# A change to a kernel

A Trainium2 kernel in raw Bass. Each change is traced through the code before it is run; then its result is given, and at the end why.

## The inputs

From the reference program:

~~~python
kernel_name = 'mk_lm_tower_d2_tok_ids768_r4_8aaa90'
~~~

The reference program's inputs, by name, type and shape:

~~~text
x: int32 [8, 512]
L0_tok_wte: float32 [50257, 192]
L0_tok_W_proj: float32 [512, 192]
L0_tok_ln_w: float32 [192]
L0_tok_ln_b: float32 [192]
L0_tok_W_val: float32 [512, 192]
L0_tok_W_out: float32 [192, 512]
L0_tok_trace0: float32 [8, 64, 64]
L0_attn_W_qkv: float32 [192, 576]
L0_attn_W_proj: float32 [192, 192]
L0_attn_b_proj: float32 [192]
L0_attn_proj_mat: float32 [44, 16]
L0_ffn_phi: float32 [192, 64, 1]
L0_ffn_scale: float32 [1]
L0_ffn_w1: float32 [64, 192, 768]
L0_ffn_b1: float32 [64, 768]
L0_ffn_w2: float32 [64, 768, 192]
L0_ffn_b2: float32 [64, 192]
L1_attn_w_qkv: float32 [192, 576]
L1_attn_b_qkv: float32 [576]
L1_attn_w_proj: float32 [192, 192]
L1_attn_b_proj: float32 [192]
L1_ffn_ln1_g: float32 [192]
L1_ffn_ln1_b: float32 [192]
L1_ffn_qkv_w: float32 [192, 576]
L1_ffn_qkv_b: float32 [576]
L1_ffn_proj_w: float32 [192, 192]
L1_ffn_proj_b: float32 [192]
L1_ffn_ln2_g: float32 [192]
L1_ffn_ln2_b: float32 [192]
L1_ffn_gate_w: float32 [192, 8]
L1_ffn_w1: float32 [8, 192, 768]
L1_ffn_b1: float32 [8, 768]
L1_ffn_w2: float32 [8, 768, 192]
L1_ffn_b2: float32 [8, 192]
~~~

## The kernel

This version passes the check below. Parts that the changes do not touch are left out, as marked.

~~~python
import concourse.bass as bass
from concourse import mybir
F32 = mybir.dt.float32
BF16 = mybir.dt.bfloat16
I32 = mybir.dt.int32
U32 = mybir.dt.uint32
ALU = mybir.AluOpType
ACT = mybir.ActivationFunctionType
AX = mybir.AxisListType
RED = bass.bass_isa.ReduceOp
P = 128
B, S, D = 8, 512, 192
T = S // P
NT = B * T
DC = 96
NC = D // DC
TH, TD = 8, 64
NH, HD = 12, 16
NG, HG = 3, 4
NF = 44
NE, HID = 64, 768
NX = 8
KH = HID // P
MAGIC = 12582912.0
# ... lines 25 to 37 left out
GE, RING = 4, 3
EXPERT = HID + HH + KH * D
H_AT, X_AT, C_AT = 0, 24576, 49152
R_AT = C_AT + 6144
E_AT = R_AT + 8 * SLOT
END = 207872
class Cut:
    def __init__(self, arena, at, end):
        self.arena, self.at, self.end = arena, at, end
    def __call__(self, parts, shape, dt=F32):
# ... lines 48 to 65 left out
class Link:
    def __init__(self, eng, sem, base=0):
        self.eng, self.sem, self.base, self.n = eng, sem, base, 0
    def __call__(self, ins):
        self.n += 1
        ins.then_inc(self.sem, 1)
        self.eng.wait_ge(self.sem, self.base + self.n)
class Semaphores:
    def __init__(self):
        self.held = []
    def new(self, nc, name):
        self.held.append(nc.alloc_semaphore(name))
        return self.held[-1]
    def recycle(self, nc, keep):
        done = [s for s in self.held if s not in keep]
# ... lines 81 to 89 left out
            def _(pool):
                for a, b in runs:
                    pool.sem_clear(range(a, b))
# ... lines 93 to 96 left out
class Signal:
    def __init__(self, nc, name, per=1, credit=0):
        self.sem, self.per, self.credit = SEMS.new(nc, name), per, credit
    def start(self, eng):
        if self.credit:
            eng.sem_inc(self.sem, self.credit)
    def wait(self, eng, b, k):
        eng.wait_ge(self.sem, b * self.per + (k + self.credit))
# ... lines 105 to 115 left out
    m.arena_t = nc.alloc_sbuf_tensor("arena", [P, END // 4], F32)
    m.arena = m.arena_t.ap()
    m.ps = nc.alloc_psum_tensor("ps", [P, 8, 512], F32).ap()
    c = Cut(m.arena, C_AT, R_AT)
    m.H = Cut(m.arena, H_AT, X_AT)(P, [B, T, D])
# ... lines 121 to 131 left out
    m.small = c
# ... lines 133 to 137 left out
def embed_and_trace(nc, m, io):
# ... lines 139 to 152 left out
    ps = m.ps
    sem = lambda name: SEMS.new(nc, name)
# ... lines 155 to 160 left out
    s_cp, s_c, s_y, s_yc, s_u, s_uc, s_g, s_gc, s_t, s_tc = (sem(n) for n in (
        "c_ready", "c_copied", "yt_ready", "yt_copied", "update_ready", "trace_ready", "u_ready",
        "u_copied", "g_ready", "g_copied"))
    s_lk, s_h, s_hc, s_l3, s_sk = (sem(n) for n in (
        "embed_chain", "h_product", "h_stored", "embed_chain3", "embed_stats_chain"))
    with nc.Block(no_gpsimd_drain=True) as block:
        @block.sync
        def _(sp):
            sp.dma_start(idx, io.x.rearrange("b (p t) -> p b t", t=T)).then_inc(s_idx, 16)
            for dst, src in ((lnw, io.tok_ln_w.partition_broadcast(P)), (lnb, io.tok_ln_b.partition_broadcast(P))):
                sp.dma_start(dst, src).then_inc(s_lw, 16)
            for dst, src in ((WpT, io.tok_WpT.rearrange("(c p) n -> p c n", c=NC)),
                             (WvT, io.tok_WvT.rearrange("(c p) n -> p c n", c=NC)),
                             (WoT, io.tok_WoT.rearrange("(h p) n -> p h n", h=TH)),
                             (Wp, io.tok_W_proj.rearrange("(k p) n -> p k n", p=P)),
                             (tr0, io.tok_trace0T.rearrange("h q p -> q h p"))):
                sp.dma_start(dst, src).then_inc(s_w, 16)
# ... lines 178 to 198 left out
        def _(v):
# ... lines 200 to 244 left out
            with v.Fori(0, B // 2) as i:
                for j in range(2):
                    b = 2 * i + j
                    Hb = m.H[:, bass.ds(b, 1), :, :].rearrange("p o t d -> p (o t) d")
# ... lines 249 to 357 left out
        act.activation(work, var, ACT.Sqrt, bias=m.eps, scale=1.0 / D).then_inc(s_std, 1)
    return vector, scalar
def linear_attention(nc, m, io):
# ... lines 361 to 377 left out
    ps, xts = m.ps, io.la_xt
    sem = lambda name: SEMS.new(nc, name)
    S1 = lambda n, per=1, credit=1: Signal(nc, f"la_{n}", per, credit)
# ... lines 381 to 414 left out
        def _(act):
            ln_s(act)
        @block.tensor
        def _(pe):
            pe.wait_ge(s_w, 16 * 11)
            for s in range(2):
                for c in range(NC):
                    for half in range(2):
                        ins = pe.matmul(ps[0:DC, 4 * s + 2 * c + half, 0:FH],
                                        WT[:, 2 * s + half, c * DC:(c + 1) * DC], BD, start=True, stop=True)
            ins.then_inc(s_wx, 1)
        @block.vector
        def _(v):
            ln_v(v)
            v.wait_ge(s_w, 16 * 11)
            for s in range(2):
                v.tensor_copy(Wx[:, s, :, 0:D], W[:, :, s * D:(s + 1) * D])
            v.wait_ge(s_wx, 1)
            v.tensor_scalar(Wx[:, :, :, D:FW].rearrange("p s c (h f) -> p (s c) h f", h=2),
                            ps[0:DC, 0:8, 0:FH].rearrange("p (n h) f -> p n h f", h=2), 0.5, None,
                            ALU.mult).then_inc(s_wxc, 1)
            v.wait_ge(s_mask, 3)
    def products(pe, b, j, t, kind, free, done):
        free.wait(pe, b, t - 1)
        for at, w, bank, to in ((0, D + FH, 0, 0), (D + FH, FH, 1, D)):
# ... lines 440 to 454 left out
    with nc.Block(no_gpsimd_drain=True) as block:
# ... lines 456 to 487 left out
        def _(pool):
            pool.wait_ge(s_mx, 1)
            pool.partition_all_reduce(gmax, gmax, P, RED.max).then_inc(s_gm, 1)
# ... lines 491 to 503 left out
        def _(sp):
            with sp.Fori(0, B // 2) as i:
                for j in range(2):
                    b = 2 * i + j
                    xc.wait(sp, b, 1)
                    sp.dma_start(xts[bass.ds(b, 1)].rearrange("o p c s -> (o p) c s"), XTs[j]).then_inc(s_xs[j], 16)
            for j in range(2):
                sp.wait_ge(s_xs[j], 16 * (B // 2) + 1)
        @block.tensor
        def _(pe):
            xt.start(pe)
            kp.start(pe)
            def turn(b):
                xn.wait(pe, b, 1)
                xc.wait(pe, b, 0)
                for c in range(NC):
                    for t in range(T):
                        ins = pe.transpose(ps[0:DC, 4 + c, t * P:(t + 1) * P], XN[:, t, c * DC:(c + 1) * DC], m.ident)
                ins.then_inc(xt.sem, 1)
# ... lines 523 to 535 left out
    g3 = Cut(m.arena, g2.at, END)
# ... lines 537 to 541 left out
    with nc.Block(no_gpsimd_drain=True) as block:
        @block.sync
        def _(sp):
            with sp.Fori(0, B // 2) as i:
                for j in range(2):
                    b = 2 * i + j
                    prev(sp, vp, i, j)
                    sp.dma_start(XTs[j], xts[bass.ds(b, 1)].rearrange("o p c s -> (o p) c s")).then_inc(xl[j], 16)
# ... lines 550 to 605 left out
        def _(pe):
            for s in (vp, kv, kvt):
                s.start(pe)
            def turn(b):
                kvs.wait(pe, b, 1)
                kvb.wait(pe, b, 0)
                for a in range(6):
                    w = 6 * HW
                    ins = pe.transpose(ps[0:2 * NF, 6 + a // 3, a % 3 * w:(a % 3 + 1) * w],
                                       KVs[:, a // 3, a % 3 * 2 * NF:(a % 3 + 1) * 2 * NF], m.ident[0:w, 0:w])
                ins.then_inc(kvt.sem, 1)
# ... lines 617 to 651 left out
    with nc.Block(no_gpsimd_drain=True) as block:
        @block.sync
        def _(sp):
            with sp.Fori(0, B // 2) as i:
                for j in range(2):
                    b = 2 * i + j
                    prev(sp, qp, i, j)
                    sp.dma_start(XTs[j], xts[bass.ds(b, 1)].rearrange("o p c s -> (o p) c s")).then_inc(xq[j], 16)
                    prev(sp, num, i, j)
                    sp.dma_start(KX[j].rearrange("p w a k d -> p (w a k d)"),
                                 KVA[:, bass.ds(b, 1)].rearrange("p o w a k d -> p (o w a k d)")).then_inc(xq[j], 16)
        @block.vector
        def _(v):
# ... lines 665 to 667 left out
            def chain(b, link, t):
# ... lines 669 to 731 left out
        def _(pe):
            for s in (qp, qt, num, pr):
                s.start(pe)
            def turn(b, t):
                qe.wait(pe, b, t + 1)
                qc.wait(pe, b, t)
                for a in range(6):
                    ins = pe.transpose(ps[0:2 * NF, 4 + a // 3, a % 3 * P:(a % 3 + 1) * P],
                                       QD[t % 2][:, a * 2 * NF:(a + 1) * 2 * NF], m.ident)
                ins.then_inc(qt.sem, 1)
# ... lines 742 to 794 left out
def soft_moe(nc, m, io):
# ... lines 796 to 802 left out
    g3 = Cut(m.arena, m.small.at, R_AT)
    phi, phisq = g3(DC, [NC, NE]), g3(DC, [NC, NE])
    ones, pick = g3(DC, [DC]), g3(GE, [GE, 32])
# ... lines 806 to 811 left out
    g2.at = shared
    HG, HT = two(P, [HID]), two(P, [KH, P])
    YS = two(P, [D])
    scale = m.sc[0:DC, 2:3]
    r2, nrm = m.wk[1], m.wk[2]
    ps = m.ps
    sem = lambda name: SEMS.new(nc, name)
# ... lines 819 to 823 left out
        def _(sp):
            sp.dma_start(phi, io.sm_phi.rearrange("(c p) n o -> p c (n o)", c=NC)).then_inc(s_w, 16)
            sp.dma_start(scale, io.sm_scale.partition_broadcast(DC)).then_inc(s_w, 16)
            sp.dma_start(b2, io.sm_b2).then_inc(s_w, 16)
# ... lines 828 to 849 left out
        def _(act):
            ln_s(act)
            act.activation(nrm, m.var, ACT.Sqrt).then_inc(s_n, 1)
            act.wait_ge(s_sum, 1)
            act.activation(phisq[:, 0, :], ps[0:DC, 0, 0:NE], ACT.Sqrt).then_inc(s_nr, 1)
        @block.tensor
        def _(pe):
            pe.wait_ge(s_sq, 1)
            pe.wait_ge(s_ch, 1)
            for c in range(NC):
                ins = pe.matmul(ps[0:DC, 0, 0:NE], ones, phisq[:, c, :], start=(c == 0), stop=(c == NC - 1))
            ins.then_inc(s_sum, 1)
    S1 = lambda n: Signal(nc, f"sm_{n}", 1, 2)
# ... lines 863 to 867 left out
    mx, ex, ce, s_lk = S1("slot_max"), S1("dispatch_exp"), S1("combine_exp"), sem("sm_chain")
    def side_by_side(eng, steps, chain=None, links=0):
# ... lines 870 to 875 left out
    with nc.Block(no_gpsimd_drain=True) as block:
# ... lines 877 to 918 left out
        def _(act):
            for s in (xc, lc, ex, ce, ctc):
                s.start(act)
            def turned(b, j):
# ... lines 923 to 938 left out
        def _(pe):
            for s in (xt, lg, ln, dn, ct, xs):
                s.start(pe)
            def turn(b, j):
                xb.wait(pe, b, 1)
                dnc.wait(pe, b, -1)
                ctc.wait(pe, b, -1)
                for c in range(NC):
                    for t in range(T):
                        ins = pe.transpose(ps[0:DC, 4 * j + c, t * P:(t + 1) * P], XB[j][:, t, c * DC:(c + 1) * DC],
                                           m.ident)
                ins.then_inc(xt.sem, 1)
# ... lines 951 to 988 left out
        def _(sp):
            for g in range(RING):
                for part in range(2):
                    ring_load(sp, m, io, B1, g, part)
        @block.gpsimd
        def _(pool):
            pool.memset(pick, 0.0).then_inc(s_pick, 1)
            pool.wait_ge(s_pick, 1)
            pool.affine_select(out=pick, in_=pick, compare_op=ALU.not_equal, fill=1.0, base=0,
                               pattern=[[-1, GE], [0, 32]], channel_multiplier=1).then_inc(s_pick, 1)
            pool.wait_ge(s_pick, 2)
# ... lines 1000 to 1002 left out
    s_y = [nc.alloc_semaphore(f"sm_out_stored{j}") for j in range(2)]
    ysf = Signal(nc, "sm_out_buffer_free", 1, 2)
    s_ty = nc.alloc_semaphore("sm_out_loaded")
# ... lines 1006 to 1069 left out
        def _(sp):
            for g in range(RING, NGR):
                hp.wait(sp, g - RING, 1)
                ring_load(sp, m, io, B1, g, 0)
                yp.wait(sp, g - RING, 1)
                ring_load(sp, m, io, B1, g, 1)
# ... lines 1076 to 1087 left out
    s_b, cst, yo, hh = sem("sm_b2_added"), Signal(nc, "sm_combine_staged", 1, 2), \
        Signal(nc, "sm_mixed", 1, 2), Signal(nc, "sm_stream_updated", 1, 2)
    CS = [x[0:NE, 0, :] for x in XT]
    with nc.Block(no_gpsimd_drain=True) as block:
        @block.vector
        def _(v):
            hh.start(v)
            v.tensor_tensor(YB, YB, b2[:, None, :].to_broadcast([NE, B, D]), ALU.add).then_inc(s_b, 1)
# ... lines 1096 to 1105 left out
        def _(act):
            cst.start(act)
            with act.Fori(0, B // 2) as i:
                for j in range(2):
                    b = 2 * i + j
                    yo.wait(act, b, -1)
                    act.activation(CS[j], CT[:, b, :], ACT.Copy).then_inc(cst.sem, 1)
        @block.tensor
        def _(pe):
            yo.start(pe)
            pe.wait_ge(s_b, 1)
# ... lines 1117 to 1125 left out
def quantised_attention(nc, m, io):
    g2 = Cut(m.arena, R_AT, END)
    QF, KF = g2(P, [B, NG, S]), g2(P, [B, NG, S])
    VF = g2(P, [B, T, D])
    half = lambda a: a.rearrange("p b g s -> p b (g s)").bitcast(BF16)[:, :, NG * S:2 * NG * S].rearrange(
        "p b (g s) -> p b g s", g=NG)
    QI, KI = half(QF), half(KF)
    VI = VF.rearrange("p b t d -> p (b t d)").bitcast(BF16).rearrange(
        "p (b t h d) -> p b t h d", b=B, t=T, h=NH)
    WPb, bp, OQ = g2(P, [NG, D], BF16), g2(P, [D]), g2(P, [NG, S], BF16)
    TMP = g2(P, [NG * S])
    after = g2.at
# ... lines 1138 to 1144 stand in the diff
    s_qkv, c_exp, nci, pmax, s_p, s_o = (sc[:, n:n + 1] for n in range(22, 28))
    am3, scl3, inv3, s_out = (sc[:, n:n + 1] for n in range(28, 32))
    ps = m.ps
    sem = lambda name: SEMS.new(nc, name)
    ln_v, ln_s = layer_norm_constants(nc, m, "qa_ln")
# ... lines 1150 to 1155 stand in the diff
    with nc.Block(no_gpsimd_drain=True) as block:
        @block.sync
        def _(sp):
            sp.dma_start(Wf, io.qa_W.rearrange("(c p) n -> p c n", c=NC)).then_inc(s_w, 16)
            sp.dma_start(bv, io.qa_b[2 * D:3 * D].partition_broadcast(P)).then_inc(s_w, 16)
# ... lines 1161 to 1166 stand in the diff
                with nc.allow_non_contiguous_dma(reason="a few hundred bias words"):
                    sp.dma_start(BQ[rows], io.qa_b[0:2 * D].rearrange("(s j d) -> j d s", s=2 * NG, j=HG)[j]
                                 ).then_inc(s_w, 16)
# ... lines 1170 to 1175 stand in the diff
            pool.memset(am, 0.0).then_inc(s_z, 1)
            pool.wait_ge(s_am, 1)
            pool.partition_all_reduce(am, am, P, RED.max).then_inc(s_ar, 1)
        @block.vector
        def _(v):
            ln_v(v)
            with v.Fori(0, B) as b:
                for t in range(T):
                    v.tensor_scalar(m.X[:, b, t, :], m.H[:, b, t, :], m.mean[:, b, t:t + 1],
                                    m.rstd[:, b, t:t + 1], ALU.subtract, ALU.mult).then_inc(s_x, 1)
                v.wait_ge(s_x, T * b + T)
                v.tensor_reduce(AM[:, b, 0:1], m.X[:, b, :, :], AX.XY, ALU.max, apply_absolute_value=True
                                ).then_inc(s_mg, 1)
            l = Link(v, s_ch)
            v.wait_ge(s_w, 16 * (3 + 2 * HG))
# ... lines 1191 to 1199 left out
            l(v.tensor_scalar(Wf, Wf, inv[0:DC, 1:2], MAGIC, ALU.mult, ALU.add))
            v.tensor_scalar(WQ[:, :, :, 0:HD],
                            Wf[:, :, 0:2 * D].rearrange("p c (h d) -> p c h d", d=HD), MAGIC, None, ALU.subtract)
            v.tensor_scalar(WV, Wf[:, :, 2 * D:3 * D], MAGIC, None, ALU.subtract)
            l(v.tensor_scalar(WPf, WPf, inv[:, 2:3], MAGIC, ALU.mult, ALU.add))
            l(v.tensor_scalar(WPb, WPf, MAGIC, None, ALU.subtract))
        @block.scalar
        def _(act):
# ... lines 1208 to 1214 stand in the diff
        @block.scalar
        def _(act):
            for s in (tm, xc, ev):
                s.start(act)
            def scale(b):
                xq.wait(act, b, 0)
                act.activation(TMP[:, 0:T * D], batch_of(m.X, b).rearrange("p o t d -> p (o t d)"), ACT.Identity,
                               bias=magic, scale=inv[:, 0:1]).then_inc(tm.sem, 1)
            def turned(b, j):
                xt.wait(act, b, 1)
                vp.wait(act, b, -2)
# ... lines 1226 to 1232 stand in the diff
                                         ps[:, 1 + s, :], ACT.Identity, bias=BQ[:, s:s + 1], scale=s_qkv)
                ins.then_inc(ev.sem, 1)
            def batch(b, j, ahead):
                if ahead:
                    scale(b + 1)
                store(b, 0)
                if ahead:
                    turned(b + 1, 1 - j)
                store(b, 1)
            scale(0)
            turned(0, 0)
# ... lines 1244 to 1249 left out
        def _(v):
            xq.start(v)
            vd.start(v)
            def round_x(b):
                tm.wait(v, b, 1)
                xt.wait(v, b, 0)
                v.tensor_scalar(XQ, TMP[:, 0:T * D].rearrange("p (t d) -> p t d", t=T), MAGIC, None,
                                ALU.subtract).then_inc(xq.sem, 1)
            def batch(b, ahead):
# ... lines 1259 to 1266 left out
                ev.wait(v, b, 1)
# ... lines 1268 to 1272 left out
                ev.wait(v, b, 2)
# ... lines 1274 to 1280 left out
            v.tensor_reduce(am2, AM.rearrange("p b s -> p s b"), AX.X, ALU.max).then_inc(s_mx, 1)
# ... lines 1282 to 1289 left out
        def _(pool):
            pool.wait_ge(s_mx, 1)
            pool.partition_all_reduce(am2, am2, P, RED.max).then_inc(s_mr, 1)
        @block.tensor
        def _(pe):
            for s in (xt, qk, vp):
                s.start(pe)
            def turn(b):
                xq.wait(pe, b, 1)
                xc.wait(pe, b, 0)
                tb = ps[0:DC, 0, :].bitcast(BF16)
                for c in range(NC):
                    for t in range(T):
                        at = c * S + t * P
                        ins = pe.transpose(tb[:, at:at + P], XQ[:, t, c * DC:(c + 1) * DC], m.identb)
                ins.then_inc(xt.sem, 1)
            def values(b, j, u):
                vd.wait(pe, b, u)
                for t in range(2):
                    for c in range(NC):
                        ins = pe.matmul(ps[:, 7, t * D:(t + 1) * D],
                                        XQT[j][:, c, (2 * u + t) * P:(2 * u + t + 1) * P], WV[:, c, :],
                                        start=(c == 0), stop=(c == NC - 1))
# ... lines 1313 to 1328 stand in the diff
                for j in range(2):
# ... lines 1330 to 1386 stand in the diff
    sp1, nbs, ex = Signal(nc, "qa_scores", N1, N1 + 1), Signal(nc, "qa_row_max", N1, 4), \
        Signal(nc, "qa_row_sum", N1, 4)
    s_lk = sem("qa_pass1_chain")
    with nc.Block(no_gpsimd_drain=True) as block:
        @block.sync
        def _(sp):
# ... lines 1393 to 1395 left out
            with sp.Fori(0, B // 2) as i:
                for j in range(2):
                    b = 2 * i + j
                    for q in range(HG):
                        if q == 0:
                            prev(sp, sp1, i, j)
                            sp.wait_ge(s_qz, 2)
                        sp.dma_start(QM[j][32 * q:32 * q + 32].rearrange("p (g j) s -> p g j s", j=HG)[:, :, q, :],
                                     QI[32 * q:32 * q + 32, b, :, :]).then_inc(sg[j].sem, 16)
                    sp.dma_start(io.routed_in[bass.ds(b * region, region)].rearrange("(n p h) d -> p n (h d)", p=P, h=2),
                                 pad_rows[:, None, :].to_broadcast([P, PART, 2 * RW])).then_inc(m.padded, 16)
# ... lines 1407 to 1413 stand in the diff
                    sg[j].wait(pe, i, 16 * HG)
                    for n in range(N1):
                        h, u = n // 2, n % 2
                        ex.wait(pe, b, n - 3)
                        for t in (2 * u, 2 * u + 1):
                            ins = pe.matmul(ps[:, 2 * (n % 4) + t % 2, :], QM[j][:, h, t * P:(t + 1) * P],
                                            KI[:, b, h // HG, :], start=True, stop=True)
                        ins.then_inc(sp1.sem, 1)
        @block.vector
        def _(v):
            with v.Fori(0, B) as b:
                for n in range(N1):
                    h, u = n // 2, n % 2
# ... lines 1427 to 1432 stand in the diff
            for b in range(B):
                for n in range(N1):
                    pool.wait_ge(s_lk, b * N1 + (n + 1))
# ... lines 1436 to 1441 stand in the diff
            c_reg = act.alloc_register("qa_c_exp_rows")
            act.reg_load(c_reg, c_exp[0:1, :].bitcast(I32))
            for b in range(B):
                for n in range(N1):
                    h, u = n // 2, n % 2
                    nbs.wait(act, b, n + 1)
                    for t in (2 * u, 2 * u + 1):
                        bank = ps[:, 2 * (n % 4) + t % 2, :]
                        ins = act.activation(bank, bank, ACT.Exp, bias=nb[n % 4][:, t % 2:t % 2 + 1],
                                             scale=c_reg, accum_out=RS[:, b, t, at_head(h):at_head(h) + 1])
                    ins.then_inc(ex.sem, 1)
    g4 = Cut(m.arena, mark, END)
    BP = TMP[:, S:S + 3 * B * T * NH // 2].bitcast(BF16).rearrange("p (n h k) -> p n h k", h=NH, k=3)
# ... lines 1455 to 1474 stand in the diff
            v.wait_ge(s_ln, 1)
            l(v.scalar_tensor_tensor(out=W_, in0=W_, scalar=nci, in1=rows(MXq), op0=ALU.mult,
                                     op1=ALU.subtract))
            for k in range(3):
                l(v.tensor_copy(BP[:, :, :, k], W_))
                if k < 2:
                    l(v.tensor_tensor(W_, W_, BP[:, :, :, k], ALU.subtract))
            v.sem_inc(s_bp, 1)
# ... lines 1483 to 1492 stand in the diff
            act.activation(W_, rows(RS), ACT.Ln, scale=s_p).then_inc(s_ln, 1)
# ... lines 1494 to 1499 stand in the diff
            pe.wait_ge(s_a, 9)
            out = ps[0:3 * NH, 0:4, :].bitcast(BF16)
            for b in range(B):
                for t in range(T):
                    at = b % 2 * S + t * P
                    ins = pe.transpose(out[:, b // 2, at:at + P],
                                       BP[:, b * T + t, :, :].rearrange("p h k -> p (h k)"), m.identb)
                if b % 4 == 3:
                    ins.then_inc(s_bt, 1)
        @block.sync
        def _(sp):
# ... lines 1511 to 1520 stand in the diff
    OF, OM = QF, g5(P, [B, NG])
    NU = 2 * NH
    st, pe_, rd = Signal(nc, "qa_scores_turned", NU, 3), Signal(nc, "qa_exp", NU, 3), Signal(nc, "qa_p_rounded", NU, 3)
    av, of = Signal(nc, "qa_read_out", NU, NU + 1), Signal(nc, "qa_out_stored", NG, 2)
    s_om = sem("qa_out_max")
    with nc.Block(no_gpsimd_drain=True) as block:
        @block.sync
        def _(sp):
            with sp.Fori(1, B // 2) as i:
# ... lines 1530 to 1540 stand in the diff
            def scores(b, j, n):
                g, c, heads = unit(n)
                pe_.wait(pe, b, n - 2)
                for q, _, h in heads:
                    ins = pe.matmul(ps[:, 2 * (n % 3) + q, :], QM[j][:, h, c * P:(c + 1) * P],
                                    QI[:, bass.ds(b, 1), g, :].rearrange("p o s -> p (o s)"),
                                    start=True, stop=True)
                ins.then_inc(st.sem, 1)
            def batch(b, i, j, ahead):
                for n in range(NU):
# ... lines 1551 to 1553 left out
                    elif ahead:
                        if n + 2 == NU:
                            pe.wait_ge(km[1 - j], 16 * (HG + 1) * (i + j + 1))
# ... lines 1557 to 1564 left out
            pe.wait_ge(km[0], 16 * (HG + 1))
# ... lines 1566 to 1573 left out
        def _(act):
            pe_.start(act)
            c_reg = act.alloc_register("qa_c_exp_turned")
            act.reg_load(c_reg, c_exp[0:1, :].bitcast(I32))
            for b in range(B):
                for n in range(NU):
                    st.wait(act, b, n + 1)
                    rd.wait(act, b, n - 1)
                    act.activation(PF[n % 2], ps[:, 2 * (n % 3):2 * (n % 3) + 2, :].rearrange("p a s -> p (a s)"),
                                   ACT.Exp, scale=c_reg).then_inc(pe_.sem, 1)
        @block.vector
        def _(v):
            rd.start(v)
            of.start(v)
            def out(b, j, g):
                OFb = OF[:, bass.ds(b, 1), g, :].rearrange("p o s -> p (o s)")
                av.wait(v, b, 2 * HG * (g + 1))
# ... lines 1591 to 1605 left out
    s_e, s_f, s_g = sem("qa_final_chain"), sem("qa_final_max"), sem("qa_final_max_of_all")
# ... lines 1607 to 1609 left out
    with nc.Block(no_gpsimd_drain=True) as block:
        @block.gpsimd
        def _(pool):
            pool.wait_ge(s_f, 1)
            pool.partition_all_reduce(am3, am3, P, RED.max).then_inc(s_g, 1)
        @block.vector
        def _(v):
# ... lines 1617 to 1619 left out
            v.wait_ge(s_om, B * NG)
            v.tensor_reduce(am3, OM, AX.XY, ALU.max).then_inc(s_f, 1)
# ... lines 1622 to 1624 left out
            def round_out(b, j):
                to.wait(v, b, 1)
                pr.wait(v, b, -1)
                v.tensor_scalar(OQs[j], TMP.rearrange("p (g s) -> p g s", g=NG), MAGIC, None,
                                ALU.subtract).then_inc(oq.sem, 1)
            def add(b, j):
                Hb = m.H[:, bass.ds(b, 1), :, :].rearrange("p o t d -> p (o t) d")
                pr.wait(v, b, 1)
# ... lines 1633 to 1640 stand in the diff
            with v.Fori(0, B // 2 - 1) as i:
                for j in range(2):
                    round_out(2 * i + (j + 1), 1 - j)
                    add(2 * i + j, j)
            round_out(B - 1, 1)
# ... lines 1646 to 1648 left out
        def _(act):
            to.start(act)
            act.wait_ge(s_e, 3)
            with act.Fori(0, B) as b:
                oq.wait(act, b, 0)
                act.activation(TMP, OF[:, b, :, :].rearrange("p g s -> p (g s)"), ACT.Identity, bias=magic,
                               scale=inv3).then_inc(to.sem, 1)
# ... lines 1656 to 1668 left out
def prev(eng, signal, i, j):
    n = signal.per
    eng.wait_ge(signal.sem, n * (2 * i + j) + (signal.credit - n))
# ... lines 1672 to 1675 left out
def routed_attention(nc, m, io):
# ... lines 1677 to 1683 left out
    MB, before, allb = gx(P, [T + 1, NX], BF16), gx(P, [P], BF16), gx(P, [P], BF16)
# ... lines 1685 to 1695 left out
    Wp, bp = g2(P, [NG, D]), g2(P, [D])
# ... lines 1697 to 1703 left out
    BP, BT = g6(P, [B * T, 3, NH], BF16), g6(3 * NH, [B, S], BF16)
    M = MX.rearrange("p b t h -> p (b t) h")
    AHEAD = B - 2
    ps, ra = m.ps, m.wk[1]
    parts = io.ra_parts
    sem = lambda name: SEMS.new(nc, name)
# ... lines 1710 to 1712 left out
    with nc.Block(no_gpsimd_drain=True) as block:
        @block.sync
        def _(sp):
            sp.dma_start(W[0:DC], io.ra_W.rearrange("(c p) n -> p c n", c=NC)).then_inc(s_w, 16)
            sp.dma_start(W[DC:DC + 1, 0, :], io.ra_b[None, :]).then_inc(s_w, 16)
            sp.dma_start(bp, io.ra_bproj.partition_broadcast(P)).then_inc(s_w, 16)
# ... lines 1719 to 1727 left out
            for j in range(HG):
                sp.dma_start(Wp[32 * j:32 * j + HD], io.ra_Wproj.rearrange(
                    "(g j d) n -> j d g n", g=NG, j=HG)[j]).then_inc(s_w, 16)
        @block.gpsimd
        def _(pool):
            pool.memset(Wp, 0.0).then_inc(s_z, 1)
        @block.vector
        def _(v):
# ... lines 1736 to 1744 left out
            v.wait_ge(s_w, 16 * (5 + HG))
            v.memset(XT[DC:DC + 1, 0, :], 1.0)
        @block.scalar
        def _(act):
            ln_s(act)
            act.wait_ge(s_v4, 1)
            act.activation(m.wk[2], m.wk[2], ACT.Sqrt, bias=m.eps).then_inc(s_s4, 1)
    S1 = lambda n, per=1, credit=1: Signal(nc, f"ra_{n}", per, credit)
# ... lines 1753 to 1762 left out
    s_c, s_bt, s_bc = (sem(f"ra_shift_{n}") for n in ("parts", "turned", "copied"))
    def split_maxima(pool, b):
        rows = slice(b * T, (b + 1) * T)
        for k in range(3):
            pool.tensor_copy(BP[:, rows, k, :], M[:, rows, :]).then_inc(s_c, 1)
            pool.wait_ge(s_c, 5 * b + 2 * k + 1)
            if k < 2:
                pool.tensor_tensor(M[:, rows, :], M[:, rows, :], BP[:, rows, k, :], ALU.subtract).then_inc(s_c, 1)
                pool.wait_ge(s_c, 5 * b + 2 * k + 2)
    def turn_parts(pe, b, t, bank):
        at = b % 2 * S + t * P
# ... lines 1774 to 1777 left out
    def shift_rows(sp, b):
        for k in range(3):
            sp.dma_start(ST_[b % 2][0][KR + k:KR + k + 1, :, :], BT[NH * k:NH * k + NH, b, :]).then_inc(sl[b % 2], 16)
    def load_stacks(eng, b, j, done, sides=(0, 1)):
        one = slice(b, b + 1) if isinstance(b, int) else bass.ds(b, 1)
        for k in sides:
            for n, pair in enumerate(PAIRS):
                src = parts[one].rearrange("o k n f (j d) s -> (o k) n d (f j) s", d=HD)[k, pair[k]]
                eng.dma_start(ST_[j][k][HD * n:HD * n + HD, :, :], src).then_inc(done, 16)
    with nc.Block(no_gpsimd_drain=True) as block:
# ... lines 1788 to 1812 left out
        def _(act):
# ... lines 1814 to 1817 left out
            with act.Fori(0, B) as b:
                xt.wait(act, b, 1)
                for c in range(NC):
                    ins = act.activation(XT[0:DC, c, :], ps[0:DC, 4 + c, :], ACT.Identity, bias=gb[:, 1, c:c + 1],
                                         scale=gb[:, 0, c:c + 1])
# ... lines 1823 to 1883 left out
        def _(sp):
            with sp.Fori(0, B // 2) as i:
                for j in range(2):
                    b = 2 * i + j
                    for k in range(2):
                        p2.wait(sp, b, k + 1)
                        for n in range(3):
                            dst = parts[bass.ds(b, 1)].rearrange("o k n f c s -> (o k) n c f s")[k, n]
# ... lines 1892 to 1902 left out
        def _(pe):
            for s in (xt, qp, u1):
                s.start(pe)
            def turn(b, c):
                if c == 0:
                    xn.wait(pe, b, 1)
                    qc.wait(pe, b, 0)
                for t in range(T):
                    ins = pe.transpose(ps[0:DC, 4 + c, t * P:(t + 1) * P], XN[:, t, c * DC:(c + 1) * DC], m.ident)
                if c == NC - 1:
                    ins.then_inc(xt.sem, 1)
# ... lines 1914 to 1966 left out
    NS = NG * T
    st, ex, av = S1("scores_turned", 2 * NS, 2 * NS + 1), S1("exp", 2 * NS, 3), S1("read_out", NS, NS + 1)
# ... lines 1969 to 1971 left out
    SG = lambda n, per=1: Signal(nc, f"ra_gate_{n}", per, 0)
    gv, gr, xa, gt, gc, lp, lc, mk, rk, po = SG("var"), SG("rstd"), SG("rows_normed"), SG("rows_turned", 2), \
        SG("rows_turned_copied", 2), SG("logits"), SG("logits_copied"), SG("masks"), SG("ranks"), SG("places")
    s_gl, s_gb, s_ir, s_d, s_e, s_te = (sem(f"ra_gate_{n}") for n in (
        "chain", "rows_scaled", "return_rows_set", "gap", "gap_exp", "tile_tables"))
# ... lines 1977 to 1983 left out
    with nc.Block(no_gpsimd_drain=True) as block:
# ... lines 1985 to 2108 left out
        def _(act):
            ex.start(act)
            def turned_copy(p, c, bank):
                gt.wait(act, p, c + 1)
                lp.wait(act, p, 0)
                act.activation(XT2[:, c, :], ps[0:DC, bank, :], ACT.Identity, bias=gb2[:, 1, c:c + 1],
                               scale=gb2[:, 0, c:c + 1]).then_inc(gc.sem, 1)
# ... lines 2116 to 2129 left out
        def _(v):
# ... lines 2131 to 2134 left out
            chain, gate = Link(v, s_l3), Link(v, s_gl)
# ... lines 2136 to 2249 left out
        def _(pool):
# ... lines 2251 to 2253 left out
            def scale(p):
# ... lines 2255 to 2292 left out
    rows = io.routed_in.rearrange("(n p h) d -> n p h d", p=P, h=2)[bass.ds(at, 1)].rearrange("o p h d -> (o p) h d")
# ... lines 2294 to 2298 left out
def routed_experts(nc, m, io):
    ps, GT, WR, wl = m.ps, m.GT, m.WR, m.wl
    xd, yd = io.routed_in, io.routed_out
    sem = lambda name: SEMS.new(nc, name)
    w = m.after_rows
    two = lambda shape: [w(P, shape) for _ in range(2)]
    XM, XT, HT, YM = m.XM, two([2, TR]), two([KH, TR]), two([2, D])
# ... lines 2306 to 2326 left out
        def _(pool):
            yf.start(pool)
            for n in range(NTILE):
                j = n % 2
                yc.wait(pool, n, 1)
                for h in range(2):
                    pool.indirect_dma_start(yd, bass.IndirectOffsetOnAxis(ap=back[n % 4][:, h:h + 1], axis=0),
                                            YM[j][:, h, :], None).then_inc(m.ym[j], 16)
                pool.wait_ge(m.ym[j], 32 * (n // 2 + 1))
                pool.sem_inc(yf.sem, 1)
# ... lines 2337 to 2417 left out
    s_g = [nc.alloc_semaphore(f"re_rows_back{b}") for b in range(B)]
    s_a, s_f = sem("re_sum_chain"), sem("re_sum_ready")
    s_o = nc.alloc_semaphore("out_stored")
# ... lines 2421 to 2437 left out
        def _(sp):
            for b in range(B):
                for k in range(2):
                    at = (k * B + b) * S
                    sp.dma_start(Y[:, b, k, :, :], rows_of(yd[at:at + S])).then_inc(s_g[b], 16)
        @block.scalar
        def _(act):
            for b in range(B):
                act.wait_ge(s_f, b + 1)
                act.dma_start(rows_of(io.out[b]), m.H[:, b, :, :]).then_inc(s_o, 16)
            act.wait_ge(s_o, 16 * B)
def kernel_program(nc, io):
    io.sm_scratch = nc.dram_tensor("sm_scratch", [NE, B, D], F32).ap()
    io.la_xt = nc.dram_tensor("la_xt", [B, DC, NC, S], F32).ap()
    io.ra_parts = nc.dram_tensor("ra_parts", [B, 2, 3, NC, DC, S], BF16).ap()
# ... lines 2453 to 2506 left out
~~~

## The check

Each version is built for the chip and then run in the instruction-level simulator with its race detector on. The run must end, and the outputs must be finite and agree with the reference within bounds. A version can fail by a data race, a semaphore race, a deadlock, NaN or inf, wrong values, a read of memory that it has not written, or a refusal by the build. The simulator fills memory that was never written with NaN and refuses most reads of bytes that still belong to an earlier tile.

## Change 1, to the kernel above

~~~diff
--- before.py
+++ after.py
@@ -1138,7 +1138,8 @@
     XQ, XQT = g2(P, [T, D], BF16), [g2(DC, [NC, S], BF16) for _ in range(2)]
     Wf, WQ, WV = g2(DC, [NC, 3 * D]), g2(DC, [NC, 2 * NH, 32], BF16), g2(DC, [NC, D], BF16)
     WPf, BQ, bv = TMP[:, 0:NG * D].rearrange("p (g d) -> p g d", g=NG), g2(P, [2 * NG]), g2(P, [D])
-    magic, AM = m.small(P, [1]), m.small(P, [B, 3])
+    magic, magic_k, AM = m.small(P, [1]), m.small(P, [1]), m.small(P, [B, 3])
+    above = m.small(HD, [1])
     sc = m.sc
     am, scl, inv = sc[:, 4:7], sc[:, 7:10], sc[:, 10:13]
     am2, scl2, inv2 = sc[:, 13:16], sc[:, 16:19], sc[:, 19:22]
@@ -1150,6 +1151,7 @@
     s_w, s_z, s_ch, s_am, s_ar, s_mg, s_tw, s_x = (sem(f"qa_{n}") for n in (
         "weights_loaded", "padding_zeroed", "prep_chain", "maxima", "maxima_of_all", "magic_set", "w_scaled",
         "rows_normed"))
+    s_one = sem("qa_ones_rows")
     def quant_scale(link, v, am, scl, inv):
         link(v.tensor_scalar(scl, am, 1.0 / 127.0, 1e-8, ALU.mult, ALU.max))
         link(v.reciprocal(inv, scl))
@@ -1161,6 +1163,8 @@
             sp.dma_start(bp, io.qa_bproj.partition_broadcast(P)).then_inc(s_w, 16)
             sp.wait_ge(s_z, 2)
             for j in range(HG):
+                one_rows = slice(32 * j + HD, 32 * j + HD + 3)
+                sp.dma_start(magic_k[one_rows], above[0:3]).then_inc(s_one, 16)
                 rows = slice(32 * j, 32 * j + HD)
                 sp.dma_start(WPf[rows], io.qa_Wproj.rearrange("(g j d) n -> j d g n", g=NG, j=HG)[j]
                              ).then_inc(s_w, 16)
@@ -1170,6 +1174,8 @@
         @block.gpsimd
         def _(pool):
             pool.memset(WPf, 0.0).then_inc(s_z, 1)
+            pool.memset(magic_k, MAGIC)
+            pool.memset(above, MAGIC + 1.0)
             pool.memset(BQ, 0.0).then_inc(s_z, 1)
             pool.memset(magic, MAGIC)
             pool.memset(WQ, 0.0)
@@ -1208,7 +1214,7 @@
             ln_s(act)
     S1 = lambda n, per=1, credit=1: Signal(nc, f"qa_{n}", per, credit)
     tm, xq, xt, xc, qk, ev, vp, vd = S1("x_scaled"), S1("x_rounded"), S1("x_turned"), S1("x_turned_copied"), \
-        S1("q_k_products"), S1("q_k_stored", 2), S1("v_products", 2, 3), S1("v_stored", 2)
+        S1("q_k_products", 2), S1("q_k_stored", 2), S1("v_products", 2, 3), S1("v_stored", 2)
     s_lk, s_mx, s_mr = sem("qa_qkv_chain"), sem("qa_qkv_maxima"), sem("qa_qkv_maxima_of_all")
     batch_of = lambda ap, b: ap[:, bass.ds(b, 1)]
     with nc.Block(no_gpsimd_drain=True) as block:
@@ -1226,7 +1232,7 @@
                 act.activation(XQT[j], ps[0:DC, 0, :].bitcast(BF16).rearrange("p (c s) -> p c s", c=NC),
                                ACT.Copy).then_inc(xc.sem, 1)
             def store(b, k):
-                qk.wait(act, b, 1)
+                qk.wait(act, b, k + 1)
                 for g in range(NG):
                     s = NG * k + g
                     ins = act.activation(batch_of((QF, KF)[k], b)[:, :, g, :].rearrange("p o s -> p (o s)"),
@@ -1313,16 +1319,17 @@
                 ins.then_inc(vp.sem, 1)
             def batch(b, j, ahead):
                 xc.wait(pe, b, 1)
-                ev.wait(pe, b, 0)
-                for s in range(2 * NG):
-                    for c in range(NC):
-                        ins = pe.matmul(ps[:, 1 + s, :],
-                                        WQ[:, c, HG * s:HG * s + HG, :].rearrange("p h d -> p (h d)"),
-                                        XQT[j][:, c, :], start=(c == 0), stop=(c == NC - 1))
-                ins.then_inc(qk.sem, 1)
+                for k in range(2):
+                    ev.wait(pe, b, k - 1)
+                    for s in range(NG * k, NG * k + NG):
+                        for c in range(NC):
+                            ins = pe.matmul(ps[:, 1 + s, :],
+                                            WQ[:, c, HG * s:HG * s + HG, :].rearrange("p h d -> p (h d)"),
+                                            XQT[j][:, c, :], start=(c == 0), stop=(c == NC - 1))
+                    ins.then_inc(qk.sem, 1)
+                    if ahead and k == 0:
+                        turn(b + 1)
                 values(b, j, 0)
-                if ahead:
-                    turn(b + 1)
                 values(b, j, 1)
             turn(0)
             with pe.Fori(0, B // 2 - 1) as i:
@@ -1330,57 +1337,61 @@
                     batch(2 * i + j, j, True)
             batch(B - 2, 0, True)
             batch(B - 1, 1, False)
-    tq, rq = Signal(nc, "qa_scaled", 3, 1), Signal(nc, "qa_rounded", 3, 2)
-    s_on, s_one, s_qz = sem("qa_ones_set"), sem("qa_ones_rows"), sem("qa_spread_zeroed")
+    tq, rq = Signal(nc, "qa_scaled", 3, 0), Signal(nc, "qa_rounded", 4, 1)
+    s_qz, s_vt, s_kt = (sem(f"qa_{n}") for n in ("spread_zeroed", "v_scaled", "k_scaled"))
     g3 = Cut(m.arena, after, END)
     QM = [Cut(m.arena, X_AT + 12288 * j, C_AT)(P, [NH, S], BF16) for j in range(2)]
-    ones = g3(P, [NG * S], BF16)
-    TM = [TMP, Cut(m.arena, g3.at, END)(P, [NG * S])]
+    gt = Cut(m.arena, g3.at, END)
+    TM = [TMP] + [gt(P, [NG * S]) for _ in range(2)]
+    scaled = lambda src, b: src[:, bass.ds(b, 1), :, :].rearrange("p o x y -> p (o x y)")
+    def round_v(v, b, rounded):
+        VIb = VI[:, b, :, :, :].rearrange("p t h d -> p (t h) d")
+        v.tensor_scalar(VIb[:, :, HD:2 * HD], rounded, 0.0, None, ALU.mult)
+        return v.tensor_scalar(VIb[:, :, 0:HD], rounded, MAGIC, None, ALU.subtract)
     with nc.Block(no_gpsimd_drain=True) as block:
         @block.scalar
         def _(act):
-            tq.start(act)
+            act.wait_ge(s_one, 16 * HG)
             with act.Fori(0, B // 2) as i:
-                for j, (k, (src, n)) in [(j, kk) for j in range(2) for kk in enumerate(
-                        ((QF, NG * S), (KF, NG * S), (VF, T * D)))]:
-                    b = 2 * i + j
-                    rq.wait(act, b, k - 1)
-                    act.activation(TM[(j + k) % 2][:, 0:n], src[:, bass.ds(b, 1), :, :].rearrange(
-                        "p o x y -> p (o x y)"), ACT.Identity, bias=magic, scale=inv2[:, k:k + 1]
-                        ).then_inc(tq.sem, 1)
+                for n, (j, src, bias, k) in enumerate(((0, QF, magic, 0), (0, KF, magic_k, 1), (1, QF, magic, 0))):
+                    if n == 0:
+                        rq.wait(act, i, 0)
+                    elif n == 2:
+                        rq.wait(act, i, 1)
+                    act.activation(TM[n % 2], scaled(src, 2 * i + j), ACT.Identity, bias=bias,
+                                   scale=inv2[:, k:k + 1]).then_inc(tq.sem, 1)
+            rq.wait(act, B // 2, 0)
+            for b in range(2):
+                act.activation(TM[b][:, 0:T * D], VF[:, b, :, :].rearrange("p t d -> p (t d)"), ACT.Identity, bias=magic,
+                               scale=inv2[:, 2:3]).then_inc(s_vt, 1)
         @block.vector
         def _(v):
             rq.start(v)
-            v.memset(ones, 1.0).then_inc(s_on, 1)
+            v.wait_ge(s_one, 16 * HG)
             with v.Fori(0, B // 2) as i:
-                for j in range(2):
-                    b = 2 * i + j
-                    for k, dst in enumerate((QI, KI)):
-                        tq.wait(v, b, k + 1)
-                        v.tensor_scalar(dst[:, bass.ds(b, 1), :, :].rearrange("p o g s -> p (o g s)"),
-                                        TM[(j + k) % 2], MAGIC, None, ALU.subtract).then_inc(rq.sem, 1)
-                    tq.wait(v, b, 3)
-                    VIb = VI[:, bass.ds(b, 1), :, :, :].rearrange("p o t h d -> p (o t h) d")
-                    rounded = TM[j][:, 0:T * D].rearrange("p (h d) -> p h d", d=HD)
-                    v.tensor_scalar(VIb[:, :, HD:2 * HD], rounded, 0.0, None, ALU.mult)
-                    v.tensor_scalar(VIb[:, :, 0:HD], rounded, MAGIC, None, ALU.subtract).then_inc(rq.sem, 1)
+                rq.wait(v, i, 0)
+                v.tensor_scalar(TM[2], scaled(KF, 2 * i + 1), inv2[:, 1:2], magic_k, ALU.mult, ALU.add).then_inc(s_kt, 1)
+                for n, (j, dst, k) in enumerate(((0, QI, 0), (0, KI, 1), (1, QI, 0), (1, KI, 1))):
+                    if n < 3:
+                        tq.wait(v, i, n + 1)
+                    else:
+                        v.wait_ge(s_kt, i + 1)
+                    v.tensor_scalar(scaled(dst, 2 * i + j), TM[n % 2 if n < 3 else 2], MAGIC, None, ALU.subtract
+                                    ).then_inc(rq.sem, 1)
+            for b in range(2):
+                v.wait_ge(s_vt, b + 1)
+                round_v(v, b, TM[b][:, 0:T * D].rearrange("p (h d) -> p h d", d=HD))
         @block.gpsimd
         def _(pool):
             for j in range(2):
                 pool.memset(QM[j].rearrange("p h s -> p (h s)").bitcast(F32), 0.0).then_inc(s_qz, 1)
-        @block.sync
-        def _(sp):
-            sp.wait_ge(s_on, 1)
-            rq.wait(sp, B - 1, 3)
-            for j in range(HG):
-                rows = slice(32 * j + HD, 32 * j + HD + 3)
-                sp.dma_start(KI[rows].rearrange("p b g s -> p b (g s)"),
-                             ones[0:3, None, :].to_broadcast([3, B, NG * S])).then_inc(s_one, 16)
     RS, MXq = g3(P, [B, T, NH]), g3(P, [B, T, NH])
     VS = [OQ.rearrange("p g s -> p (g s)").rearrange("p (t h d) -> p t h d", t=T, h=NH),
           g3(P, [T, NH, 32], BF16)]
     at_head = lambda h: h % HG * NG + h // HG
     mark = g3.at
+    s_a, s_b, s_c, s_ln, s_bp, s_bt, s_bc, s_q = (sem(f"qa_shift_{n}") for n in (
+        "chain", "max", "max_of_all", "log", "parts", "turned", "copied", "rows"))
     nb = [g3(P, [2]) for _ in range(4)]
     sg = [Signal(nc, f"qa_q_spread{j}", 16 * HG, 0) for j in range(2)]
     N1 = 2 * NH
@@ -1407,7 +1418,6 @@
         @block.tensor
         def _(pe):
             sp1.start(pe)
-            pe.wait_ge(s_one, 16 * HG)
             with pe.Fori(0, B // 2) as i:
                 for j in range(2):
                     b = 2 * i + j
@@ -1427,6 +1437,10 @@
                     sp1.wait(v, b, n + 1)
                     v.tensor_reduce(MXq[:, b, 2 * u:2 * u + 2, at_head(h)], ps[:, 2 * (n % 4):2 * (n % 4) + 2, :], AX.X,
                                     ALU.max).then_inc(s_lk, 1)
+            ex.wait(v, B - 1, N1)
+            l = Link(v, s_a)
+            l(v.tensor_reduce(pmax, RS, AX.XYZ, ALU.min))
+            v.reciprocal(pmax, pmax).then_inc(s_b, 1)
         @block.gpsimd
         def _(pool):
             nbs.start(pool)
@@ -1436,6 +1450,8 @@
                     ex.wait(pool, b, n - 3)
                     pool.tensor_scalar(nb[n % 4], MXq[:, b, 2 * (n % 2):2 * (n % 2) + 2, at_head(n // 2)], c_exp, -1.0,
                                        ALU.mult, ALU.mult).then_inc(nbs.sem, 1)
+            pool.wait_ge(s_b, 1)
+            pool.partition_all_reduce(pmax, pmax, P, RED.max).then_inc(s_c, 1)
         @block.scalar
         def _(act):
             ex.start(act)
@@ -1455,20 +1471,23 @@
     BT = g4(3 * NH, [B, S], BF16)
     W_ = TMP[:, 0:B * NH * T].rearrange("p (n h) -> p n h", h=NH)
     rows = lambda a: a.rearrange("p b t h -> p (b t) h")
-    s_a, s_b, s_c, s_ln, s_bp, s_bt, s_bc, s_q = (sem(f"qa_shift_{n}") for n in (
-        "chain", "max", "max_of_all", "log", "parts", "turned", "copied", "rows"))
+    s_q2 = sem("qa_shift_rows_pool")
+    TV = QF.rearrange("p b g s -> p b (g s)")[:, :, 0:T * D]
     km = [sem(f"qa_k_spread{j}") for j in range(2)]
     def spread(sp, b, j):
         for q in range(HG):
             sp.dma_start(QM[j][32 * q:32 * q + 32].rearrange("p (g j) s -> p g j s", j=HG)[:, :, q, :],
                          KI[32 * q:32 * q + 32, b, :, :]).then_inc(km[j], 16)
         sp.dma_start(VS[j], VI[:, b, :, :, :]).then_inc(km[j], 16)
+    def shift_rows(eng, groups, done):
+        for q in groups:
+            for g in range(NG):
+                row, at = 32 * q + HD, 3 * (q * NG + g)
+                eng.dma_start(QI[row:row + 3, :, g, :], BT[at:at + 3, :, :]).then_inc(done, 16)
     with nc.Block(no_gpsimd_drain=True) as block:
         @block.vector
         def _(v):
-            l = Link(v, s_a)
-            l(v.tensor_reduce(pmax, RS, AX.XYZ, ALU.min))
-            v.reciprocal(pmax, pmax).then_inc(s_b, 1)
+            l = Link(v, s_a, 1)
             v.wait_ge(s_c, 1)
             l(v.tensor_scalar(s_p, pmax, 1.0 / 127.0, 1e-8, ALU.mult, ALU.max))
             l(v.tensor_tensor(s_o, s_p, scl2[:, 2:3], ALU.mult))
@@ -1483,10 +1502,13 @@
             v.wait_ge(s_bt, 1)
             v.tensor_copy(BT[:, 0:4, :].rearrange("p (u b) s -> p u (b s)", u=2),
                           ps[0:3 * NH, 0:2, :].bitcast(BF16)).then_inc(s_bc, 1)
+            for b in range(2, B):
+                v.wait_ge(s_vt, b + 1)
+                round_v(v, b, TV[:, b, :].rearrange("p (h d) -> p h d", d=HD))
         @block.gpsimd
         def _(pool):
-            pool.wait_ge(s_b, 1)
-            pool.partition_all_reduce(pmax, pmax, P, RED.max).then_inc(s_c, 1)
+            pool.wait_ge(s_bc, 2)
+            shift_rows(pool, (2, 3), s_q2)
         @block.scalar
         def _(act):
             act.wait_ge(s_a, 2)
@@ -1494,6 +1516,9 @@
             act.wait_ge(s_bt, 2)
             act.activation(BT[:, 4:8, :].rearrange("p (u b) s -> p u (b s)", u=2),
                            ps[0:3 * NH, 2:4, :].bitcast(BF16), ACT.Copy).then_inc(s_bc, 1)
+            for b in range(2, B):
+                act.activation(TV[:, b, :], VF[:, b, :, :].rearrange("p t d -> p (t d)"), ACT.Identity, bias=magic,
+                               scale=inv2[:, 2:3]).then_inc(s_vt, 1)
         @block.tensor
         def _(pe):
             pe.wait_ge(s_bp, 1)
@@ -1511,10 +1536,7 @@
             for j in range(2):
                 spread(sp, j, j)
             sp.wait_ge(s_bc, 2)
-            for q in range(HG):
-                for g in range(NG):
-                    row, at = 32 * q + HD, 3 * (q * NG + g)
-                    sp.dma_start(QI[row:row + 3, :, g, :], BT[at:at + 3, :, :]).then_inc(s_q, 16)
+            shift_rows(sp, (0, 1), s_q)
     g5 = Cut(m.arena, mark, END)
     PF = [g5(P, [2 * S]) for _ in range(2)]
     PB = [TMP[:, j * S:(j + 1) * S].bitcast(BF16) for j in range(2)]
@@ -1530,11 +1552,17 @@
                 for j in range(2):
                     prev(sp, av, i, j)
                     spread(sp, 2 * i + j, j)
+        @block.gpsimd
+        def _(pool):
+            with pool.Fori(0, B) as b:
+                Hb = m.H[:, bass.ds(b, 1), :, :].rearrange("p o t d -> p (o t) d")
+                pool.tensor_tensor(Hb, Hb, bp[:, None, :].to_broadcast([P, T, D]), ALU.add)
         @block.tensor
         def _(pe):
             st.start(pe)
             av.start(pe)
-            pe.wait_ge(s_q, 16 * NG * HG)
+            pe.wait_ge(s_q, 16 * NG * 2)
+            pe.wait_ge(s_q2, 16 * NG * 2)
             def unit(n):
                 g, c, pair = n // (2 * T), n // 2 % T, n % 2
                 return g, c, [(q, 2 * pair + q, HG * g + 2 * pair + q) for q in range(2)]
@@ -1633,8 +1661,6 @@
                 v.scalar_tensor_tensor(out=Hb, in0=ps[:, 4 * j:4 * j + T, 0:D], scalar=s_out, in1=Hb, op0=ALU.mult,
                                        op1=ALU.add).then_inc(hh.sem, 1)
                 hh.wait(v, b, 1)
-                v.tensor_tensor(Hb, Hb, bp[:, None, :].to_broadcast([P, T, D]), ALU.add).then_inc(s_e, 1)
-                v.wait_ge(s_e, 3 + b + 1)
                 for t in range(T):
                     v.bn_stats(m.ST[:, bass.ds(b, 1), t, :].rearrange("p o k -> p (o k)"), Hb[:, t, :])
             round_out(0, 0)
~~~

### Trace

1. Hunks in order.
 - `magic_k` [P,1] and `above` [HD,1] come from `m.small`.
 - `s_one` moves up to the prep block.
 - Sync gains four DMAs `above[0:3]` -> `magic_k[one_rows]`.
 - Pool gains two memsets.
 - `qk` becomes two per batch; `store` waits `k + 1`.
 - PE splits the Q and K products over banks 1-3 and 4-6, and `turn(b + 1)` moves between the halves.
 - The rounding block is rewritten: TM[0..2], `tq` (3,0), `rq` (4,1), `s_kt`, `s_vt`, `round_v`; `ones` and its DMA go.
 - `s_a` and its fellows are made earlier. The PE wait on `s_one` goes.
 - The `pmax` reduction moves into pass 1 on vector and pool.
 - In the shift block, V batches 2-7 go through `TV`, and `shift_rows` is split over sync and pool with `s_q`, `s_q2`.
 - In pass 2, pool adds `bp` to H. The vector add with its `s_e` pair goes from the final block.

2. `magic_k`: does the DMA see finished memsets? Pool issues both new memsets before `pool.memset(BQ, 0.0).then_inc(s_z, 1)`, and sync waits `s_z` 2. The Trainium skill's GPSIMD page has each Q7 core take instructions in turn, and completion needs all eight, so the BQ increment covers both. Each DMA moves [3,1] at partitions 32j+16..18 from partitions 0-2. Four give 64, and act and vector wait `16 * HG` = 64. MAGIC+1 = 12582913 is exact in fp32.

3. Does this replace the ones rows of KI? Padded columns of WQ are memset to 0 and BQ there is 0, so KF rows 16-18 of each 32 are 0. Then 0*inv + MAGIC+1 - MAGIC = 1. Other padding rows give 0. Q uses `magic`, so its rows are 0 and pass 1 is unchanged. The maxima come from QF and KF, before any one exists.

4. `qk`: value after batch b, half k is 1 + 2b + k + 1. `store` waits 2b + (k+1) + 1, equal. b=0: 2, 3; b=3: 8, 9; b=7: 16, 17.
 `ev.wait(pe, b, k - 1)` asks 2b + k. With credit 1 that is 2b+k-1 stores. For k=0, b=3, five stores include store(2,0), the last reader of banks 1-3. For k=1, six include store(2,1), the reader of banks 4-6. At b=0, k=0 the wait is 0.

5. Can the moved `turn(b + 1)` close a cycle?
 - It waits `xq` for b+1 and `xc.wait(pe, b+1, 0)` = b+2, already met by turned(b).
 - `xq` comes from `round_x(b + 1)`, which needs `tm` (act's `scale(b + 1)`, first in its batch) and transposes of b.
 - Act then does store(b,0) on half 0, turned(b+1) on the new transposes, store(b,1) on half 1: the PE's new order. Its `vp.wait(act, b+1, -2)` asks only for the products of b-1.
 - The place of `round_x(b + 1)` in the vector's `batch` is among omitted lines 1259 to 1266. If it stood behind a wait for values(b,0), the vector and PE would block each other. The printed lines do not show that.

6. Rounding block, act side. `rq` starts at 1; `rq.wait(act, i, 0)` asks 4i+1, all earlier rounds. n=2 reuses TM[0] and asks 4i+2, so round n=0 has finished. i=0: 1, 2; i=2: 9, 10; i=3: 13, 14. `tq` has no start and credit 0: waits 3i+1, 3i+2, 3i+3 match three increments a trip.
 Vector writes TM[2] after `rq.wait(v, i, 0)`, so its own earlier read is complete; `s_kt` i+1 precedes the read. Both pointer scalars are fp32, so they share one dtype, as the Vector engine page demands of a pair. Multiply then add may round differently from act's fused form only near ties.

7. In-place views. QI is the upper 3072 bytes of each 6144-byte QF batch. TM is complete before QI or KI is written, and KF of the odd batch is read before `s_kt`.
 After the loop `rq.wait(act, B // 2, 0)` asks 17 = 1 + 16. V batches 0 and 1 fill TM[0], TM[1]; vector waits 1 and 2 before overwriting VF by VI. TM[2] is not used again.

8. Space: R_AT is 49152 + 6144 = 55296. QF and KF take 98304, VF 24576, WPb 1152, bp 768, OQ 3072, TMP 6144, giving `after` = 189312. Two TMs need 12288 of the 18560 left. They overlie Wf, WQ and others, whose readers are in earlier blocks. RS and MXq overlie TM[1] only after the block end. `m.small` grows by a few bytes; its total cannot be formed.

9. `pmax`: `ex.wait(v, B - 1, N1)` asks 8*24+4 = 196, the credit 4 plus 192. Link then takes `s_a` to 1. The next block's `Link(v, s_a, 1)` first waits 2, so act's `s_a` 2 still means `s_p` is set and PE's 9 keeps its sense. Pool waits `s_b` before reducing; vector waits `s_c`.

10. `TV` is QF batch elements 0:768, bytes 0-3071; QI begins at 3072, so it touches neither QI nor the shift DMAs. Act writes `TV` b and increments `s_vt` to b+1 (3 for b=2, 8 for b=7); vector waits exactly that before overwriting VF. Sync's `spread` in this block reads VI only for batches 0 and 1, rounded earlier. Batches 2 and up are spread in the next block. OF reuses QF only there too.

11. `shift_rows`: groups 0,1 on sync, 2,3 on pool, six DMAs each, 96 on `s_q` and `s_q2`; PE waits `16 * NG * 2` = 96 on both. Rows are disjoint. Both wait `s_bc` 2, which only the vector and act copies together reach.

12. Pool adds `bp` to H in pass 2. Operands are SBUF fp32, legal for GpSimd, and `bp` was covered by the prep wait of 16*11. H has no other printed user in this block. There is no `then_inc`, and the block has `no_gpsimd_drain=True`. Is the final block's vector read of Hb ordered?
 Pool's next instruction is `partition_all_reduce(am3, ...).then_inc(s_g, 1)`. Each core reaches it only after its share of the adds, so `s_g` implies H is finished. The scales `s_out` and `inv3` derive from the reduced `am3`; the vector's own wait is in omitted lines 1622 to 1624. Its `round_out` needs `to`, which act gives only after `s_e` 3, the scale chain. The first `add` comes after that, so the order holds if that chain waits on `s_g`, as it needs to for the reduced maximum.

13. Final block: H + bp + scaled product only reorders a sum. `bn_stats` still follows `hh.wait(v, b, 1)`, which covers the remaining write. The removed `s_e` increments go with their only printed waits; act needs 3, still supplied by the chain.

14. No printed line gives a fault. The residual risks are the omitted vector order of step 5 and the pool addition. The riskiest new access is the undrained pool write of H, closed by the later pool reduction and its `s_g`. The forecast is a pass.

Verdict before the run: it passes the check (chance of passing: 80 in 100).

### Result

The version deadlocked.

~~~text
DeadlockException: Deadlock detected!
simulate(): machine quiescent with 21 timeline(s) still parked — deadlock:
  core 0 I-17090: parked on Pool's wait for descriptor-ring space: semaphore 131 is at 0 and must reach 96, the software DGE's count for a DMA issued earlier. If it was cleared without a dma_reset, or decremented other than by inc_swdge_sem(mode="sub"), Pool hangs here on hardware too.
  core 0 I-18170: parked on SemWait { wait: SyncWait { sync_type: semaphore, id: 211, ant_name: Some("re_t_rows_turned_copied"), wait_mode: sem_ge_imm, wait_value: Some(28), wait_reg: None }, receive_overhead_ns: 29 }
  core 0 I-18949: parked on SemWait { wait: SyncWait { sync_type: semaphore, id: 212, ant_name: Some("re_t_hidden"), wait_mode: sem_ge_imm, wait_value: Some(82), wait_reg: None }, receive_overhead_ns: 8 }
[cut]
~~~

## Trying a fix

The message's first line is Pool's: waiting for descriptor-ring space, it needs semaphore 131 at 96 and finds 0. The change gives Pool six DMAs, `shift_rows(pool, (2, 3), s_q2)`, whose increments total 6 * 16 = 96. PE waited for that count, so they had landed. `s_q2 = sem("qa_shift_rows_pool")` goes through `SEMS.new`, which enters it in `held`; `recycle` later runs `pool.sem_clear` over such semaphores. Semaphore 131 is therefore very likely `s_q2`, cleared to 0 while the ring's accounting still refers to 96. A later Pool DMA, likely among the indirect ones of the routed experts, then stalls; the waits for 28 and 82 on `re_t_` semaphores look like followers. Step 11 counted 96 but not this later reader. The repair tried here keeps the count standing. `nc.alloc_semaphore` stays outside `held`, as for `s_ty` and the `s_g` of `routed_experts`, and keeps the split over Pool. No other printed line added by the change issues a Pool DMA.

~~~diff
--- before.py
+++ after.py
@@ -1472,5 +1472,5 @@
     W_ = TMP[:, 0:B * NH * T].rearrange("p (n h) -> p n h", h=NH)
     rows = lambda a: a.rearrange("p b t h -> p (b t) h")
-    s_q2 = sem("qa_shift_rows_pool")
+    s_q2 = nc.alloc_semaphore("qa_shift_rows_pool")
     TV = QF.rearrange("p b g s -> p b (g s)")[:, :, 0:T * D]
     km = [sem(f"qa_k_spread{j}") for j in range(2)]
~~~

`s_q2` is no longer in `held`, so `recycle` does not clear it and the ring accounting finds 96. PE's wait for 96 keeps its sense. The cost is one semaphore never reused; the message shows ids up to 212 against 256, so space is probable but not proved. Wrong values, with the numeric comparison still unseen, remain as a fault that the deadlock could have hidden. A pass is the likelier result. Chance of passing: 82 in 100.

The patched version passed the check.

The run confirms that keeping `s_q2` out of `held` ends the deadlock and that the outputs agree; the patched version was not run on a chip. It cures the fault, adds no order and gives up only one semaphore's reuse. The calls of `recycle`, lines 81 to 89 inside it and lines 93 to 96 after its `sem_clear` are left out, so the try's "`recycle` later runs `pool.sem_clear`" rests partly on them. No other printed place needs mending; no hunk was proven alone.

## Why change 1 failed

The rule comes from the message: when Pool needs descriptor-ring space, it waits for the software DGE's count of a DMA issued earlier. The semaphore's last use is therefore not the last wait that the program writes. Before the change all twelve row DMAs ran on sync and counted on `s_q`. HWDGE has no SBUF descriptor ring, by the Trainium skill's page "DMA: Bandwidth & Descriptors", so recycling `s_q` was harmless. The message adds that a count cleared without a `dma_reset` hangs Pool on hardware too.

The trace in hindsight. Step 11 closed at the PE wait, treating the move of six DMAs from sync to Pool as a mere split. It assumed that a semaphore is finished with once its printed consumer has waited, and never followed `sem` into `SEMS.new`, `held` and `recycle`. Step 1 listed `s_q2` without asking how it was allocated.

The printed code offered a weak cue: several semaphores, such as `s_y` and `s_ty` of the soft-MoE part and `s_g` and `s_o` of `routed_experts`, use `nc.alloc_semaphore`, while compute chains use `sem`. It is only a cue, since sync DMAs also count on semaphores from `sem`, such as `s_one` and `km`, and the allocation of `m.ym`, on which the Pool scatter counts, is not printed.

Step 14 was wrong to say that no printed line gives a fault: the allocation of `s_q2`, the `sem_clear` over recycled semaphores and the Pool DMAs are printed, and its list of residual risks left them out. It ranked the undrained H addition as the riskiest new access; that addition stands unchanged in the patched version. The recounted values of steps 4, 6, 8 and 9 hold, as do the 96s of step 11 itself.

To carry over. When a change moves a DMA to Pool or adds one there, follow its completion semaphore past the last printed wait: if anything clears it without a `dma_reset`, or lowers it other than by `inc_swdge_sem(mode="sub")`, a later Pool DMA that needs ring space can wait for the old count for ever.
